# Buffering of the normalized-activation tiles shared by the attention and first feed-forward stages of a two-layer gated cross-attention kernel

A Trainium2 kernel in Tile, reviewed for correctness before it was run.

## The reference

~~~python
import numpy as np
import jax
import jax.numpy as jnp
def _softmax(x, axis=-1):
    return jax.nn.softmax(x, axis=axis)
def _gelu(x):
    return jax.nn.gelu(x, approximate=True)
def _silu(x):
    return jax.nn.silu(x)
def _sigmoid(x):
    return jax.nn.sigmoid(x)
def _layernorm(x, axis=-1, eps=1e-05):
    m = jnp.mean(x, axis=axis, keepdims=True)
    v = jnp.var(x, axis=axis, keepdims=True)
    return (x - m) / jnp.sqrt(v + eps)
def _scatter_add(tgt, idx, src, axis=0):
    return tgt.at[idx].add(src)
def _segment_sum(src, seg, n):
    return jax.ops.segment_sum(src, seg, n)
kernel_name = 'mk_flamingo_gated_d2_seqx_r4_0fbf85'
def setup_inputs(seed: int=0):
    np.random.seed(seed)
    _w = jnp.asarray
    def _rec_inputs():
        import jax
        import jax.numpy as jnp
        _rk = jax.random.key(seed)
        x = 7.22e-05 + 1 * jax.random.normal(jax.random.fold_in(_rk, 1), (4, 512, 256), jnp.float32)
        _lenS = 512 - jax.random.randint(jax.random.fold_in(_rk, 7), (4,), 0, max(1, 512 // 4) + 1, jnp.int32)
        _lenS2 = 512 - jax.random.randint(jax.random.fold_in(_rk, 8), (4,), 0, max(1, 512 // 4) + 1, jnp.int32)
        _ctx_1024P = jax.random.normal(jax.random.fold_in(_rk, 11), (4, 16, 256), jnp.float32)
        _ctx_1024c = jax.random.dirichlet(jax.random.fold_in(_rk, 511), 0.3 * jnp.ones((16,), jnp.float32), (4, 512))
        _ctx_1024t = jnp.einsum('bsk,bkd->bsd', _ctx_1024c, _ctx_1024P)
        _ctx_1024t = _ctx_1024t * jax.lax.rsqrt(jnp.mean(jnp.square(_ctx_1024t)) + 1e-12) * 0.953939
        ctx_1024 = 4.13588e-05 + 0.999923 * (_ctx_1024t + 0.3 * jax.random.normal(jax.random.fold_in(_rk, 611), (4, 512, 256), jnp.float32))
        _g = jax.random.normal(jax.random.fold_in(_rk, 9001), (2, 2), jnp.float32)
        _g = jnp.sign(_g) * jnp.maximum(jnp.abs(_g), 1.0) + (_g == 0) * 1.0
        g_xattn = _g[0]
        g_ffn = _g[1]
        return (x, ctx_1024, g_xattn, g_ffn)
    x, ctx_1024, g_xattn, g_ffn = _rec_inputs()
    def _L0_xattn_setup():
        import jax, jax.numpy as jnp
        import numpy as np
        import math
        D_MODEL = 256
        N_HEADS = 16
        D_K = D_MODEL // N_HEADS
        B, L = (4, 512)
        def _heads(x):
            b, l, _ = x.shape
            return x.reshape(b, l, N_HEADS, D_K).transpose(0, 2, 1, 3)
        key = jax.random.key(seed)
        ks = jax.random.split(key, 11)
        s = 1.0 / math.sqrt(D_MODEL)
        inp = {'queries': jax.random.normal(ks[0], (B, L, D_MODEL), jnp.float32), 'keys': jax.random.normal(ks[1], (B, L, D_MODEL), jnp.float32), 'values': jax.random.normal(ks[2], (B, L, D_MODEL), jnp.float32), 'Wq': jax.random.normal(ks[3], (D_MODEL, D_MODEL), jnp.float32) * s, 'bq': jax.random.normal(ks[4], (D_MODEL,), jnp.float32) * s, 'Wk': jax.random.normal(ks[5], (D_MODEL, D_MODEL), jnp.float32) * s, 'bk': jax.random.normal(ks[6], (D_MODEL,), jnp.float32) * s, 'Wv': jax.random.normal(ks[7], (D_MODEL, D_MODEL), jnp.float32) * s, 'bv': jax.random.normal(ks[8], (D_MODEL,), jnp.float32) * s, 'Wo': jax.random.normal(ks[9], (D_MODEL, D_MODEL), jnp.float32) * s, 'bo': jax.random.normal(ks[10], (D_MODEL,), jnp.float32) * s}
        return inp
    _L0_xattn_all = _L0_xattn_setup()
    _L0_xattn_in = {k: v for k, v in _L0_xattn_all.items() if k in ('Wq', 'bq', 'Wk', 'bk', 'Wv', 'bv', 'Wo', 'bo')}
    del _L0_xattn_all
    def _L0_ffn_setup():
        import jax, jax.numpy as jnp
        import numpy as np
        EPS = 1e-05
        def _quantize(W):
            gamma = jnp.mean(jnp.abs(W))
            return jnp.clip(jnp.round(W / (gamma + EPS)), -1.0, 1.0)
        key = jax.random.key(seed)
        k_x, k_w1, k_b1, k_w2, k_b2 = jax.random.split(key, 5)
        n_embd = 256
        d_ff = 4 * n_embd
        B, S = (4, 1024)
        bound1 = 1.0 / np.sqrt(n_embd)
        bound2 = 1.0 / np.sqrt(d_ff)
        x = jax.random.normal(k_x, (B, S, n_embd), dtype=jnp.float32)
        W1 = jax.random.uniform(k_w1, (d_ff, n_embd), jnp.float32, -bound1, bound1)
        b1 = jax.random.uniform(k_b1, (d_ff,), jnp.float32, -bound1, bound1)
        W2 = jax.random.uniform(k_w2, (n_embd, d_ff), jnp.float32, -bound2, bound2)
        b2 = jax.random.uniform(k_b2, (n_embd,), jnp.float32, -bound2, bound2)
        return {'x': x, 'W1': W1, 'b1': b1, 'W2': W2, 'b2': b2}
    _L0_ffn_all = _L0_ffn_setup()
    _L0_ffn_in = {k: v for k, v in _L0_ffn_all.items() if k in ('W1', 'b1', 'W2', 'b2')}
    del _L0_ffn_all
    def _L1_xattn_setup():
        import jax, jax.numpy as jnp
        import numpy as np
        BETA = 256
        NUM_HEADS = 16
        NORM = (BETA // NUM_HEADS) ** (-0.5)
        key = jax.random.key(seed)
        ks = jax.random.split(key, 6)
        B, N = (4, 512)
        D_in_q = D_in_k = D_in_v = 256
        D_out_k = D_out_v = 256
        q = jax.random.normal(ks[0], (B, N, D_in_q), dtype=jnp.float32)
        k = jax.random.normal(ks[1], (B, N, D_in_k), dtype=jnp.float32)
        v = jax.random.normal(ks[2], (B, N, D_in_v), dtype=jnp.float32)
        Wq = jax.random.normal(ks[3], (D_out_k, D_in_q), dtype=jnp.float32) * D_in_q ** (-0.5)
        Wk = jax.random.normal(ks[4], (D_out_k, D_in_k), dtype=jnp.float32) * D_in_k ** (-0.5)
        Wv = jax.random.normal(ks[5], (D_out_v, D_in_v), dtype=jnp.float32) * D_in_v ** (-0.5)
        return {'q': q, 'k': k, 'v': v, 'Wq': Wq, 'Wk': Wk, 'Wv': Wv}
    _L1_xattn_all = _L1_xattn_setup()
    _L1_xattn_in = {k: v for k, v in _L1_xattn_all.items() if k in ('Wq', 'Wk', 'Wv')}
    del _L1_xattn_all
    def _L1_ffn_setup():
        import jax, jax.numpy as jnp
        import numpy as np
        H = 256
        I = 1024
        E = 4
        LN_EPS = 1e-12
        def _layer_norm(x, gamma, beta, eps=LN_EPS):
            mu = jnp.mean(x, axis=-1, keepdims=True)
            var = jnp.mean(jnp.square(x - mu), axis=-1, keepdims=True)
            return (x - mu) * jax.lax.rsqrt(var + eps) * gamma + beta
        key = jax.random.key(seed)
        ks = jax.random.split(key, 8)
        B, S = (4, 128)
        scale = 0.02
        return {'hidden_states': jax.random.normal(ks[0], (B, S, H), jnp.float32), 'W_router': jax.random.normal(ks[1], (H, E), jnp.float32) * scale, 'W1': jax.random.normal(ks[2], (E, H, I), jnp.float32) * scale, 'b1': jax.random.normal(ks[3], (E, I), jnp.float32) * scale, 'Wo': jax.random.normal(ks[4], (I, H), jnp.float32) * scale, 'bo': jax.random.normal(ks[5], (H,), jnp.float32) * scale, 'ln_gamma': jnp.ones((H,), jnp.float32), 'ln_beta': jnp.zeros((H,), jnp.float32)}
    _L1_ffn_all = _L1_ffn_setup()
    _L1_ffn_in = {k: v for k, v in _L1_ffn_all.items() if k in ('W_router', 'W1', 'b1', 'Wo', 'bo', 'ln_gamma', 'ln_beta')}
    del _L1_ffn_all
    return {'x': x, 'ctx_1024': ctx_1024, 'g_xattn': g_xattn, 'g_ffn': g_ffn, 'L0_xattn_Wq': _L0_xattn_in['Wq'], 'L0_xattn_bq': _L0_xattn_in['bq'], 'L0_xattn_Wk': _L0_xattn_in['Wk'], 'L0_xattn_bk': _L0_xattn_in['bk'], 'L0_xattn_Wv': _L0_xattn_in['Wv'], 'L0_xattn_bv': _L0_xattn_in['bv'], 'L0_xattn_Wo': _L0_xattn_in['Wo'], 'L0_xattn_bo': _L0_xattn_in['bo'], 'L0_ffn_W1': _L0_ffn_in['W1'], 'L0_ffn_b1': _L0_ffn_in['b1'], 'L0_ffn_W2': _L0_ffn_in['W2'], 'L0_ffn_b2': _L0_ffn_in['b2'], 'L1_xattn_Wq': _L1_xattn_in['Wq'], 'L1_xattn_Wk': _L1_xattn_in['Wk'], 'L1_xattn_Wv': _L1_xattn_in['Wv'], 'L1_ffn_W_router': _L1_ffn_in['W_router'], 'L1_ffn_W1': _L1_ffn_in['W1'], 'L1_ffn_b1': _L1_ffn_in['b1'], 'L1_ffn_Wo': _L1_ffn_in['Wo'], 'L1_ffn_bo': _L1_ffn_in['bo'], 'L1_ffn_ln_gamma': _L1_ffn_in['ln_gamma'], 'L1_ffn_ln_beta': _L1_ffn_in['ln_beta']}
def reference(x, ctx_1024, g_xattn, g_ffn, L0_xattn_Wq, L0_xattn_bq, L0_xattn_Wk, L0_xattn_bk, L0_xattn_Wv, L0_xattn_bv, L0_xattn_Wo, L0_xattn_bo, L0_ffn_W1, L0_ffn_b1, L0_ffn_W2, L0_ffn_b2, L1_xattn_Wq, L1_xattn_Wk, L1_xattn_Wv, L1_ffn_W_router, L1_ffn_W1, L1_ffn_b1, L1_ffn_Wo, L1_ffn_bo, L1_ffn_ln_gamma, L1_ffn_ln_beta):
    import jax
    import jax.numpy as jnp
    def _L0_xattn_ref(queries, keys, values, Wq, bq, Wk, bk, Wv, bv, Wo, bo):
        import jax, jax.numpy as jnp
        import numpy as np
        import math
        D_MODEL = 256
        N_HEADS = 16
        D_K = D_MODEL // N_HEADS
        B, L = (4, 512)
        def _heads(x):
            b, l, _ = x.shape
            return x.reshape(b, l, N_HEADS, D_K).transpose(0, 2, 1, 3)
        Q = _heads(queries @ Wq.T + bq)
        K = _heads(keys @ Wk.T + bk)
        V = _heads(values @ Wv.T + bv)
        scores = jnp.einsum('bhqd,bhkd->bhqk', Q, K) / math.sqrt(D_K)
        t = jnp.arange(L, dtype=scores.dtype)
        time_bias = -0.1 * jnp.abs(t[None, :] - t[:, None])
        attn = jax.nn.softmax(scores + time_bias[None, None], axis=-1)
        out = jnp.einsum('bhqk,bhkd->bhqd', attn, V)
        out = out.transpose(0, 2, 1, 3).reshape(queries.shape[0], L, D_MODEL)
        return out @ Wo.T + bo
    def _L0_ffn_ref(x, W1, b1, W2, b2):
        import jax, jax.numpy as jnp
        import numpy as np
        EPS = 1e-05
        def _quantize(W):
            gamma = jnp.mean(jnp.abs(W))
            return jnp.clip(jnp.round(W / (gamma + EPS)), -1.0, 1.0)
        Wq1 = _quantize(W1)
        Wq2 = _quantize(W2)
        h = jax.nn.relu(jnp.einsum('bsd,fd->bsf', x, Wq1) + b1)
        out = jnp.einsum('bsf,df->bsd', h, Wq2) + b2
        return out
    def _L1_xattn_ref(q, k, v, Wq, Wk, Wv):
        import jax, jax.numpy as jnp
        import numpy as np
        BETA = 256
        NUM_HEADS = 16
        NORM = (BETA // NUM_HEADS) ** (-0.5)
        qp = jax.nn.relu(jnp.einsum('bnd,od->bno', q, Wq))
        kp = jax.nn.relu(jnp.einsum('bnd,od->bno', k, Wk))
        vp = jax.nn.relu(jnp.einsum('bnd,od->bno', v, Wv))
        B, N, D = qp.shape
        dh = D // NUM_HEADS
        qh = qp.reshape(B, N, NUM_HEADS, dh)
        kh = kp.reshape(B, N, NUM_HEADS, dh)
        vh = vp.reshape(B, N, NUM_HEADS, vp.shape[-1] // NUM_HEADS)
        E = NORM * jnp.einsum('bqhd,bkhd->bhqk', qh, kh)
        A = jax.nn.softmax(E, axis=-1)
        out = jnp.einsum('bhqk,bkhd->bqhd', A, vh)
        return out.reshape(B, N, -1)
    def _L1_ffn_ref(hidden_states, W_router, W1, b1, Wo, bo, ln_gamma, ln_beta):
        import jax, jax.numpy as jnp
        import numpy as np
        H = 256
        I = 1024
        E = 4
        LN_EPS = 1e-12
        def _layer_norm(x, gamma, beta, eps=LN_EPS):
            mu = jnp.mean(x, axis=-1, keepdims=True)
            var = jnp.mean(jnp.square(x - mu), axis=-1, keepdims=True)
            return (x - mu) * jax.lax.rsqrt(var + eps) * gamma + beta
        B, S, _ = hidden_states.shape
        x = hidden_states.reshape(-1, H)
        logits = x @ W_router
        expert_idx = jnp.argmax(logits, axis=-1)
        h = jnp.einsum('th,ehi->tei', x, W1) + b1
        h = jax.nn.gelu(h, approximate=False)
        onehot = jax.nn.one_hot(expert_idx, E, dtype=x.dtype)
        intermediate = jnp.einsum('te,tei->ti', onehot, h)
        y = intermediate @ Wo + bo + x
        y = _layer_norm(y, ln_gamma, ln_beta)
        return y.reshape(B, S, H)
    x = x + jnp.tanh(g_xattn[0]) * _L0_xattn_ref(_layernorm(x, axis=-1), ctx_1024, ctx_1024, L0_xattn_Wq, L0_xattn_bq, L0_xattn_Wk, L0_xattn_bk, L0_xattn_Wv, L0_xattn_bv, L0_xattn_Wo, L0_xattn_bo)
    x = x + jnp.tanh(g_ffn[0]) * _L0_ffn_ref(_layernorm(x, axis=-1), L0_ffn_W1, L0_ffn_b1, L0_ffn_W2, L0_ffn_b2)
    x = x + jnp.tanh(g_xattn[1]) * _L1_xattn_ref(_layernorm(x, axis=-1), ctx_1024, ctx_1024, L1_xattn_Wq, L1_xattn_Wk, L1_xattn_Wv)
    x = x + jnp.tanh(g_ffn[1]) * _L1_ffn_ref(_layernorm(x, axis=-1), L1_ffn_W_router, L1_ffn_W1, L1_ffn_b1, L1_ffn_Wo, L1_ffn_bo, L1_ffn_ln_gamma, L1_ffn_ln_beta)
    return x
_drawn_inputs = setup_inputs
def setup_inputs(seed=0):
    import zlib
    import numpy as np
    out = dict(_drawn_inputs(seed))
    spreads = {'g_ffn': (-1.0, 0.6), 'L1_ffn_ln_gamma': (1.0, 0.6), 'L1_ffn_ln_beta': (0.0, 2.0)}
    factors = {'L0_xattn_bq': 5.359,
     'L0_xattn_bk': 64.0,
     'L0_ffn_b1': 23.049,
     'L0_ffn_b2': 64.0,
     'L1_xattn_Wq': 8.0,
     'L1_xattn_Wk': 8.0,
     'L1_xattn_Wv': 8.0,
     'L1_ffn_W_router': 64.0,
     'L1_ffn_W1': 64.0,
     'L1_ffn_b1': 64.0,
     'L1_ffn_Wo': 64.0,
     'L1_ffn_bo': 64.0}
    for name, (base, spread) in spreads.items():
        noise = np.random.default_rng([zlib.crc32(name.encode()), seed]).standard_normal(out[name].shape)
        drawn = base * np.exp(spread * noise) if base else spread * noise
        out[name] = jnp.asarray(drawn.astype(out[name].dtype))
    for name, factor in factors.items():
        out[name] = (out[name] * factor).astype(out[name].dtype)
    return out
~~~

## The kernel before

This version deadlocked:

~~~text
DeadlockException: Deadlock detected!
Tile xn_a1_0_2674 (needed by I-2697, InstTensorScalarPtr from kernel.py::198) is waiting for a slot of tag 'xn' of pool 'att' (bufs=1); all of that tag's slots are held by xn_f0_1_2543.
If the tiles on a line above must be live at the same time, raise bufs= for their tag or give some of them another tag.
  line 606, in kernel: with tile.TileContext(nc) as tc:
~~~

~~~python
from contextlib import ExitStack
import numpy as np
import concourse.bass as bass
import concourse.tile as tile
from concourse import mybir
from concourse.bass import ts
from concourse.masks import make_identity
from concourse._compat import with_exitstack
F32 = mybir.dt.float32
AF = mybir.ActivationFunctionType
ALU = mybir.AluOpType
AX = mybir.AxisListType
PSUM = bass.MemoryType.PSUM
ET = mybir.EngineType
P = 128
B, S, D = 4, 512, 256
H, DK = 16, 16
NT = S // P
NC = D // P
HG = 4
HP = 32
VW = DK + 1
FF, NF = 1024, 8
NE = 4
SCALE = 1.0 / np.sqrt(DK)
DECAY = 0.1
AHEAD = 5
SPARE = (DK, 0)
@with_exitstack
def flamingo_kernel(ctx: ExitStack, tc: tile.TileContext, t: dict, out: bass.AP):
    nc = tc.nc
    ctx.enter_context(
        tc.manual_schedule(engines={ET.PE, ET.DVE, ET.Activation, ET.Pool})
    )
    const = ctx.enter_context(tc.tile_pool(name="const", bufs=1))
    wts = ctx.enter_context(tc.tile_pool(name="wts", bufs=1))
    sml = ctx.enter_context(tc.tile_pool(name="sml", bufs=4))
    ps = ctx.enter_context(tc.tile_pool(name="ps", bufs=7, space=PSUM))
    pso = ctx.enter_context(tc.tile_pool(name="pso", bufs=1, space=PSUM))
    def bank_psum(name):
        return ps.tile([P, 512], F32, tag="bank", name=name)
    x = [const.tile([P, NT, D], F32, tag=f"x{b}", name=f"x{b}") for b in range(B)]
    cT = [const.tile([P, NC, S], F32, tag=f"cT{b}", name=f"cT{b}") for b in range(B)]
    def load_batch(b):
        nc.sync.dma_start(out=x[b], in_=t["x"][b].rearrange("(n p) d -> p n d", p=P))
        nc.scalar.dma_start(out=cT[b], in_=t["ctxT"][b].rearrange("(c p) s -> p c s", p=P))
    def load_attn(layer):
        got = []
        for src in ("wq", "wk", "wv"):
            w = const.tile([P, NC, D], F32, tag=f"{src}{layer}", name=f"{src}{layer}")
            nc.sync.dma_start(out=w, in_=t[f"{src}{layer}"].rearrange("(c p) f -> p c f", p=P))
            got.append(w)
        return got
    load_batch(0)
    attn_w = [load_attn(0)]
    qkb = const.tile([P, 2, NC], F32, tag="qkb", name="qkb")
    nc.scalar.dma_start(out=qkb, in_=t["qkb"].rearrange("r p t -> p r t"))
    half = const.tile([P, 2], F32, tag="half", name="half")
    nc.scalar.dma_start(out=half, in_=t["half"])
    ext = const.tile([P, 2, 2, NT], F32, tag="ext", name="ext")
    nc.scalar.dma_start(out=ext, in_=t["ext"])
    rows = const.tile([P, 6, D], F32, tag="rows", name="rows")
    nc.scalar.dma_start(out=rows, in_=t["rows"].partition_broadcast(P))
    bv0, bo0, b20, bo1, gam1, bet1 = (rows[:, i, :] for i in range(6))
    gates = const.tile([P, 4], F32, tag="gates", name="gates")
    nc.scalar.dma_start(out=gates, in_=t["gates"].partition_broadcast(P))
    wo0 = const.tile([P, NC, D], F32, tag="wo0", name="wo0")
    nc.scalar.dma_start(out=wo0, in_=t["wo0"].rearrange("(c p) f -> p c f", p=P))
    b10 = const.tile([P, NF], F32, tag="b10", name="b10")
    nc.scalar.dma_start(out=b10, in_=t["b10"])
    for b in range(1, B):
        load_batch(b)
    wff = wts.tile([P, 4 * FF], F32, tag="wff", name="wff")
    w1q = wff[:, 0 : 2 * FF].rearrange("p (c f) -> p c f", c=NC)
    w2q = wff[:, 2 * FF : 4 * FF].rearrange("p (c f) -> p c f", c=NF)
    nc.sync.dma_start(out=w1q, in_=t["w10"].rearrange("(c p) f -> p c f", p=P))
    nc.sync.dma_start(out=w2q, in_=t["w20"].rearrange("(c p) f -> p c f", p=P))
    attn_w.append(load_attn(1))
    wr = const.tile([P, NC, NE], F32, tag="wr", name="wr")
    nc.scalar.dma_start(out=wr, in_=t["wr"].rearrange("(c p) e -> p c e", p=P))
    b1e = const.tile([NE, FF], F32, tag="b1e", name="b1e")
    nc.scalar.dma_start(out=b1e, in_=t["b1e"])
    wo1 = const.tile([P, NF, D], F32, tag="wo1", name="wo1")
    nc.sync.dma_start(out=wo1, in_=t["wo1"].rearrange("(c p) f -> p c f", p=P))
    ident = const.tile([P, P], F32, tag="ident", name="ident")
    make_identity(nc, ident)
    ones = const.tile([P, P], F32, tag="ones", name="ones")
    nc.gpsimd.memset(ones, 1.0)
    power = const.tile([P, NT], F32, tag="power", name="power")
    nc.gpsimd.memset(power, -0.5)
    pick = const.tile([NE, NE, P], F32, tag="pick", name="pick")
    for e in range(NE):
        nc.vector.tensor_copy(pick[:, e, :], ident[:NE, e : e + 1].to_broadcast([NE, P]))
    order = const.tile([P, NT, NE], F32, tag="order", name="order")
    for e in range(NE):
        nc.gpsimd.memset(order[:, :, e : e + 1], float(NE - e))
    tg = const.tile([P, 4], F32, tag="tg", name="tg")
    nc.scalar.activation(tg, gates, AF.Tanh)
    gx0, gx1, gf0, gf1 = (tg[:, i : i + 1] for i in range(4))
    dec = const.tile([P, P], F32, tag="dec", name="dec")
    nc.gpsimd.iota(
        dec, pattern=[[1, P]], base=0, channel_multiplier=-1, allow_small_or_imprecise_dtypes=True
    )
    nc.scalar.activation(dec, dec, AF.Abs)
    nc.scalar.activation(dec, dec, AF.Exp, scale=-DECAY)
    for row, g in ((bo0, gx0), (b20, gf0), (gam1, gf1), (bet1, gf1)):
        nc.vector.tensor_scalar_mul(row, row, g)
    att = tc.tile_pool(name="att", bufs=2)
    act = att.__enter__()
    kpos = act.tile([P, S], F32, tag="p", name="kpos", bufs=6)
    nc.gpsimd.iota(
        kpos, pattern=[[1, S]], base=0, channel_multiplier=0, allow_small_or_imprecise_dtypes=True
    )
    bqk = const.tile([P, 2, NC, 2], F32, tag="bqk", name="bqk")
    for i in range(2):
        for e in range(2):
            nc.vector.tensor_scalar_mul(bqk[:, i, :, e], qkb[:, i, :], half[:, e : e + 1])
    kext = []
    for tt in range(NC):
        kext.append([])
        for e in range(2):
            kx = act.tile([P, S], F32, tag=f"kx{tt}{e}", name=f"kx{tt}{e}", bufs=1)
            beta = sml.tile([P, NT], F32, tag="beta", name=f"beta{tt}{e}")
            nc.vector.tensor_scalar(beta, ext[:, e, 1, :], bqk[:, 1, tt, e : e + 1], None, ALU.add)
            for kt in range(NT):
                nc.vector.tensor_scalar(
                    kx[:, ts(kt, P)], kpos[:, ts(kt, P)], ext[:, e, 0, kt : kt + 1],
                    beta[:, kt : kt + 1], ALU.mult, ALU.add,
                )
            kext[tt].append(kx)
    kone = const.tile([P, 2], F32, tag="kone", name="kone")
    nc.gpsimd.memset(kone, 1.0)
    nc.vector.tensor_tensor(kone, kone, half, ALU.subtract)
    VC = H * VW + HP - VW
    v_sb = []
    for i in range(2):
        v = act.tile([P, NT, VC + 1], F32, tag=f"v{i}", name=f"v{i}", bufs=1)
        nc.gpsimd.memset(v, 0.0)
        vh = v[:, :, 0 : H * VW].rearrange("p n (h w) -> p n h w", w=VW)
        for n in range(NT):
            nc.gpsimd.memset(vh[:, n, :, DK : DK + 1], 1.0)
        v_sb.append((v, vh))
    tok = sml.tile([P, NT], F32, tag="tokpos", name="tokpos", bufs=1)
    nc.gpsimd.iota(
        tok, pattern=[[-P, NT]], base=0, channel_multiplier=-1, allow_small_or_imprecise_dtypes=True
    )
    m_sb = []
    for layer in range(2):
        m_sb.append([])
        for e in range(2):
            m = act.tile([P, NT, HG, HP], F32, tag=f"m{layer}{e}", name=f"m{layer}{e}", bufs=1)
            nc.gpsimd.memset(m, 0.0)
            if layer == 0:
                for n in range(NT):
                    r = SPARE[e] + 1 + n
                    nc.gpsimd.memset(m[:, n, :, r : r + 1], -1.0)
                    nc.vector.tensor_copy(
                        m[:, n, :, r + NT : r + NT + 1],
                        tok[:, n : n + 1].unsqueeze(1).to_broadcast([P, HG, 1]),
                    )
            m_sb[layer].append(m)
    def quantize(flat, name):
        thr = sml.tile([P, 2], F32, tag="qthr", name=f"qthr_{name}")
        part = sml.tile([P, 1], F32, tag="qpart", name=f"qpart_{name}")
        def total():
            nc.vector.tensor_reduce(part, flat, AX.X, ALU.add, apply_absolute_value=True)
        def limits():
            tot = bank_psum(f"qtot_{name}")
            nc.tensor.matmul(tot[:, 0:1], lhsT=ones, rhs=part, start=True, stop=True)
            mean = sml.tile([P, 1], F32, tag="qmean", name=f"qmean_{name}")
            nc.vector.tensor_scalar(mean, tot[:, 0:1], 1.0 / (D * FF), 1e-5, ALU.mult, ALU.add)
            nc.vector.tensor_scalar(thr[:, 0:1], mean, 0.5, None, ALU.mult)
            nc.vector.tensor_scalar(thr[:, 1:2], mean, -0.5, None, ALU.mult)
        def piece(i):
            def run():
                w = flat[:, ts(i, 512)]
                neg = act.tile([P, 512], F32, tag="neg", name=f"neg_{name}{i}", bufs=1)
                nc.vector.tensor_scalar(neg, w, thr[:, 1:2], None, ALU.is_lt)
                nc.vector.scalar_tensor_tensor(w, w, thr[:, 0:1], neg, ALU.is_gt, ALU.subtract)
            return run
        return [total, limits, *(piece(i) for i in range(4))]
    def layernorm(src, dst, eps, name):
        mv = sml.tile([P, NT, 2], F32, tag="mv", name=f"mv_{name}")
        for n in range(NT):
            st = sml.tile([P, 6], F32, tag="st", name=f"st_{name}{n}")
            nc.vector.bn_stats(st, src[:, n, :])
            nc.vector.bn_aggr(mv[:, n, :], st)
        var = sml.tile([P, NT], F32, tag="var", name=f"var_{name}")
        nc.gpsimd.tensor_scalar(var, mv[:, :, 1], eps, None, ALU.add)
        rstd = sml.tile([P, NT], F32, tag="rstd", name=f"rstd_{name}")
        nc.gpsimd.tensor_tensor(rstd, var, power, ALU.pow)
        fix = sml.tile([P, NT], F32, tag="fix", name=f"fix_{name}")
        nc.gpsimd.tensor_tensor(fix, rstd, rstd, ALU.mult)
        nc.gpsimd.tensor_tensor(fix, fix, var, ALU.mult)
        nc.gpsimd.tensor_scalar(fix, fix, -0.5, 1.5, ALU.mult, ALU.add)
        nc.gpsimd.tensor_tensor(rstd, rstd, fix, ALU.mult)
        for n in range(NT):
            nc.gpsimd.tensor_scalar(
                dst[:, n, :], src[:, n, :], mv[:, n, 0:1], rstd[:, n : n + 1], ALU.subtract, ALU.mult
            )
    def transposed(src, dst, c, name):
        pt = bank_psum(f"pt_{name}{c}")
        for n in range(NT):
            nc.tensor.transpose(pt[:, ts(n, P)], src[:, n, ts(c, P)], ident)
        nc.scalar.copy(dst[:, c, :], pt)
    def residual(b, n2, aT, chunks, w, g, name):
        py = []
        def half_of(i):
            def run():
                if i == 0:
                    py.append(bank_psum(f"py_{name}{n2}").rearrange("p (i d) -> p i d", i=2))
                n = 2 * n2 + i
                for c in range(chunks):
                    nc.tensor.matmul(
                        py[0][:, i, :], lhsT=aT[:, c, ts(n, P)], rhs=w[:, c, :],
                        start=(c == 0), stop=(c == chunks - 1),
                    )
                if i == 1:
                    xs = x[b][:, 2 * n2 : 2 * n2 + 2, :]
                    nc.vector.scalar_tensor_tensor(xs, py[0], g, xs, ALU.mult, ALU.add)
            return run
        return [half_of(0), half_of(1)]
    groups = [(layer, b, g // 2, g % 2) for layer in range(2) for b in range(B) for g in range(4)]
    xTs, qs, ks, q2s, pos, os_ = {}, {}, {}, {}, {}, {}
    ps_exp = {}
    def prepare(layer, b):
        nm = f"a{layer}_{b}"
        st = {}
        def norm():
            st["xn"] = act.tile([P, NT, D], F32, tag="xn", name=f"xn_{nm}", bufs=1)
            layernorm(x[b], st["xn"], 1e-5, nm)
        def turn(c):
            def run():
                if c == 0:
                    xTs[layer, b] = act.tile([P, NC, S], F32, tag="xT", name=f"xT_{nm}", bufs=3)
                transposed(st["xn"], xTs[layer, b], c, nm)
            return run
        def values(n2):
            def run():
                wv = attn_w[layer][2]
                vh = v_sb[b % 2][1]
                pv = bank_psum(f"pv{nm}{n2}").rearrange("p (i d) -> p i d", i=2)
                for i in range(2):
                    n = 2 * n2 + i
                    for c in range(NC):
                        nc.tensor.matmul(
                            pv[:, i, :], lhsT=cT[b][:, c, ts(n, P)], rhs=wv[:, c, :],
                            start=(c == 0), stop=(c == NC - 1),
                        )
                for i in range(2):
                    to = vh[:, 2 * n2 + i, :, 0:DK]
                    of = pv[:, i, :].rearrange("p (h d) -> p h d", d=DK)
                    if layer == 0:
                        nc.vector.tensor_tensor(to, of, bv0.rearrange("p (h d) -> p h d", d=DK), ALU.add)
                    else:
                        nc.scalar.activation(to, of, AF.Relu)
            return run
        return [norm, turn(0), turn(1), values(0), values(1)]
    def project(layer, b, tt):
        nm = f"{layer}_{b}{tt}"
        wq, wk, _ = attn_w[layer]
        def product(w, src, name):
            pp = bank_psum(f"{name}{nm}")
            for c in range(NC):
                nc.tensor.matmul(
                    pp, lhsT=w[:, c, ts(tt, P)], rhs=src[:, c, :], start=(c == 0), stop=(c == NC - 1)
                )
            return pp
        def queries():
            pq = product(wq, xTs[layer, b], "pq")
            for e in range(2):
                q = act.tile([P, S], F32, tag="q", name=f"q{nm}{e}", bufs=4)
                if layer == 0:
                    nc.scalar.activation(
                        q, pq, AF.Identity, bias=bqk[:, 0, tt, e : e + 1], scale=half[:, e : e + 1]
                    )
                else:
                    nc.scalar.activation(q, pq, AF.Relu, scale=half[:, e : e + 1])
                qs[layer, b, tt, e] = q
        def keys():
            pk = product(wk, cT[b], "pk")
            for e in range(2):
                k = act.tile([P, S], F32, tag="k", name=f"k{nm}{e}", bufs=5)
                if layer == 0:
                    nc.vector.scalar_tensor_tensor(
                        k, pk, half[:, e : e + 1], kext[tt][e], ALU.mult, ALU.add
                    )
                else:
                    nc.scalar.activation(
                        k, pk, AF.Relu, bias=kone[:, e : e + 1], scale=half[:, e : e + 1]
                    )
                ks[layer, b, tt, e] = k
        return [queries, keys]
    def score(out_, lhs, rhs, i, n):
        r = slice(i * HP, (i + 1) * HP)
        nc.tensor.matmul(out_, lhsT=lhs[r, ts(n, P)], rhs=rhs[r, :], start=True, stop=True)
    def maxima(v, i):
        g = groups[v // NT]
        n = v % NT
        pm = bank_psum(f"pm{v}{i}")
        score(pm, qs[g], ks[g], i, n)
        m = m_sb[g[0]][g[3]]
        nc.vector.tensor_reduce(m[:, n, i, SPARE[g[3]] : SPARE[g[3]] + 1], pm, AX.X, ALU.max)
    def shift(s):
        g = groups[s]
        m = m_sb[g[0]][g[3]]
        pm = bank_psum(f"pmT{s}")
        for n in range(NT):
            nc.tensor.transpose(pm[:, ts(n, P)], m[:, n].rearrange("p h w -> p (h w)"), ident)
        q2 = act.tile([P, S], F32, tag="q2", name=f"q2_{s}", bufs=2)
        nc.vector.tensor_tensor(q2, qs[g], pm, ALU.subtract)
        q2s[g] = q2
    def weights(u, pair):
        g = groups[u // NT]
        kt = u % NT
        p = act.tile([P, 2, S], F32, tag="p", name=f"p{u}{pair}", bufs=6)
        banks = []
        for i in range(2):
            psc = bank_psum(f"psc{u}{pair}{i}")
            score(psc, ks[g], q2s[g], 2 * pair + i, kt)
            banks.append(psc)
        for i in range(2):
            nc.scalar.activation(p[:, i, :], banks[i], AF.Exp, scale=SCALE)
        if g[0] == 0:
            d = p[:, :, ts(kt, P)]
            nc.gpsimd.tensor_tensor(d, d, dec.unsqueeze(1).to_broadcast([P, 2, P]), ALU.mult)
        ps_exp[u, pair] = p
    def weighted(u):
        layer, b, tt, e = groups[u // NT]
        kt = u % NT
        if kt == 0:
            pos[u // NT] = pso.tile([P, S], F32, tag="po", name=f"po{u // NT}")
        po = pos[u // NT]
        for i in range(HG):
            c0 = (8 * tt + 2 * i + e) * VW
            nc.tensor.matmul(
                po[i * HP : (i + 1) * HP, :], lhsT=v_sb[b % 2][0][:, kt, c0 : c0 + HP],
                rhs=ps_exp[u, i // 2][:, i % 2, :], start=(kt == 0), stop=(kt == NT - 1),
            )
    def finish(s):
        layer, b, tt, e = groups[s]
        st = {}
        def keep():
            st["oT"] = act.tile([P, S], F32, tag="oT", name=f"oT{s}", bufs=2)
            nc.scalar.copy(st["oT"], pos[s])
        def divide():
            pn = bank_psum(f"pn{s}")
            for n in range(NT):
                nc.tensor.transpose(pn[:, ts(n, P)], st["oT"][:, ts(n, P)], ident)
            pn = pn.rearrange("p (n h w) -> p n h w", h=HG, w=HP)
            rec = sml.tile([P, NT, HG], F32, tag="rec", name=f"rec{s}")
            nc.vector.reciprocal(rec, pn[:, :, :, DK])
            if layer == 1:
                nc.vector.tensor_scalar_mul(rec, rec, gx1)
            if (tt, e) == (0, 0):
                os_[layer, b] = act.tile([P, NT, D], F32, tag="o", name=f"o{layer}_{b}", bufs=2)
            ov = os_[layer, b].rearrange("p n (t i e d) -> p n t i e d", t=NC, i=HG, e=2)
            nc.vector.tensor_tensor(
                ov[:, :, tt, :, e, :], pn[:, :, :, 0:DK],
                rec.unsqueeze(3).to_broadcast([P, NT, HG, DK]), ALU.mult,
            )
            if layer == 1 and (tt, e) == (1, 1):
                nc.gpsimd.tensor_tensor(x[b], x[b], os_[layer, b], ALU.add)
        return keep, divide
    def ffn0(b):
        st = {}
        def turn_o(c):
            def run():
                if c == 0:
                    st["oT"] = act.tile([P, NC, S], F32, tag="xT", name=f"oTT{b}", bufs=3)
                    nc.gpsimd.tensor_tensor(
                        x[b], x[b], bo0.unsqueeze(1).to_broadcast([P, NT, D]), ALU.add
                    )
                transposed(os_[0, b], st["oT"], c, f"o{b}")
            return run
        def late(k, n2, *args):
            def run():
                if (args[-1], n2) not in st:
                    st[args[-1], n2] = residual(b, n2, st[args[0]], *args[1:])
                st[args[-1], n2][k]()
            return run
        def norm():
            st["xn"] = act.tile([P, NT, D], F32, tag="xn", name=f"xn_f0_{b}", bufs=1)
            layernorm(x[b], st["xn"], 1e-5, f"f0_{b}")
            nc.gpsimd.tensor_tensor(
                x[b], x[b], b20.unsqueeze(1).to_broadcast([P, NT, D]), ALU.add
            )
        def turn(c):
            def run():
                if c == 0:
                    st["xT"] = act.tile([P, NC, S], F32, tag="xT", name=f"xTf0_{b}", bufs=3)
                transposed(st["xn"], st["xT"], c, f"f0_{b}")
            return run
        def hidden(f):
            def run():
                if f == 0:
                    st["h"] = act.tile([P, NF, S], F32, tag="h", name=f"h{b}", bufs=1)
                ph = bank_psum(f"ph{b}{f}")
                for c in range(NC):
                    nc.tensor.matmul(
                        ph, lhsT=w1q[:, c, ts(f, P)], rhs=st["xT"][:, c, :],
                        start=(c == 0), stop=(c == NC - 1),
                    )
                nc.scalar.activation(st["h"][:, f, :], ph, AF.Relu, bias=b10[:, f : f + 1])
            return run
        nothing = lambda: None
        return [
            turn_o(0), turn_o(1),
            *(late(k, n2, "oT", NC, wo0, gx0, f"wo{b}") for n2 in range(2) for k in range(2)),
            norm, nothing, nothing, nothing,
            turn(0), turn(1),
            *(hidden(f) for f in range(NF)),
            *(late(k, n2, "h", NF, w2q, gf0, f"f0{b}") for n2 in range(2) for k in range(2)),
        ]
    n_units = len(groups) * NT
    places: dict[tuple[int, int], list] = {}
    def place(jobs, first, last):
        for k, job in enumerate(jobs):
            at = int(2 * (first + (k + 0.5) * (last - first) / len(jobs)))
            places.setdefault((at // 2, at % 2), []).append(job)
    for s in range(len(groups)):
        places.setdefault((NT * s - 1, 0), []).append(lambda s=s: shift(s))
        keep, divide = finish(s)
        places.setdefault((NT * s + NT, 0), []).append(keep)
        places.setdefault((NT * s + NT + 1, 0), []).append(divide)
    for layer in range(2):
        for b in range(B):
            first = 4 * NT * (B * layer + b)
            if first:
                norm, *rest = prepare(layer, b)
                place([norm], first - 15, first - 14)
                place(rest, first - 12, first - 9)
                place(project(layer, b, 0), first - 8, first - 6)
            place(project(layer, b, 1), first, first + 2)
    place(quantize(wff[:, 0 : 2 * FF], "w1"), 4, 10)
    place(quantize(wff[:, 2 * FF : 4 * FF], "w2"), 10, 16)
    for b, (first, last) in enumerate(((18, 42), (42, 62), (62, 80), (80, 96))):
        place(ffn0(b), first, last)
    for job in prepare(0, 0) + project(0, 0, 0):
        job()
    for u in range(-AHEAD, n_units + 2):
        v = u + AHEAD
        for pair in range(2):
            if v < n_units:
                maxima(v, 2 * pair)
                maxima(v, 2 * pair + 1)
            if 0 <= u < n_units:
                weights(u, 1 - pair)
            if pair == 0 and 1 <= u <= n_units:
                weighted(u - 1)
            for job in places.pop((u, pair), ()):
                job()
    assert not places, sorted(places)
    att.__exit__(None, None, None)
    act = ctx.enter_context(tc.tile_pool(name="moe", bufs=2))
    w1e = act.tile([P, NE, NC, FF], F32, tag="w1e", name="w1e", bufs=1)
    for e in range(NE):
        nc.sync.dma_start(out=w1e[:, e], in_=t["w1e"][e].rearrange("(c p) f -> p c f", p=P))
    def route(b):
        st = {}
        def norm():
            st["xn"] = act.tile([P, NT, D], F32, tag="xn", name=f"xn_f1_{b}")
            layernorm(x[b], st["xn"], 1e-5, f"f1_{b}")
            nc.gpsimd.tensor_tensor(
                x[b], x[b], bet1.unsqueeze(1).to_broadcast([P, NT, D]), ALU.add
            )
        def turn(c):
            def run():
                if c == 0:
                    st["xT"] = act.tile([P, NC, S], F32, tag="xT", name=f"xTf1_{b}")
                transposed(st["xn"], st["xT"], c, f"f1_{b}")
            return run
        def logits():
            plg = bank_psum(f"plg{b}")[:, 0 : NT * NE].rearrange("p (n e) -> p n e", e=NE)
            for n in range(NT):
                for c in range(NC):
                    nc.tensor.matmul(
                        plg[:, n, :], lhsT=st["xT"][:, c, ts(n, P)], rhs=wr[:, c, :],
                        start=(c == 0), stop=(c == NC - 1),
                    )
            top = sml.tile([P, NT], F32, tag="top", name=f"top{b}")
            nc.vector.tensor_reduce(top, plg, AX.X, ALU.max)
            oh = sml.tile([P, NT, NE], F32, tag="oh", name=f"oh{b}")
            nc.vector.tensor_tensor(oh, plg, top.unsqueeze(2).to_broadcast([P, NT, NE]), ALU.is_ge)
            nc.vector.tensor_tensor(oh, oh, order, ALU.mult)
            nc.vector.tensor_reduce(top, oh, AX.X, ALU.max)
            nc.vector.tensor_tensor(oh, oh, top.unsqueeze(2).to_broadcast([P, NT, NE]), ALU.is_equal)
            st["oh"] = oh
        def turn_oh():
            poh = bank_psum(f"poh{b}")
            for n in range(NT):
                nc.tensor.transpose(poh[:NE, ts(n, P)], st["oh"][:, n, :], ident)
            st["ohT"] = sml.tile([NE, S], F32, tag="ohT", name=f"ohT{b}", bufs=2)
            nc.scalar.copy(st["ohT"], poh[:NE, :])
        def masked(e):
            def run():
                if e == 0:
                    st["xm"] = act.tile([P, NE, NC, S], F32, tag="xm", name=f"xm{b}")
                pe = bank_psum(f"pe{b}{e}")
                nc.tensor.matmul(pe, lhsT=pick[:, e, :], rhs=st["ohT"], start=True, stop=True)
                for c in range(NC):
                    nc.vector.tensor_tensor(st["xm"][:, e, c, :], st["xT"][:, c, :], pe, ALU.mult)
                if e == 0:
                    nc.gpsimd.tensor_tensor(
                        st["xn"], st["xn"], bo1.unsqueeze(1).to_broadcast([P, NT, D]), ALU.add
                    )
            return run
        return st, [norm, turn(0), turn(1), logits, turn_oh, *(masked(e) for e in range(NE))]
    def experts(b, st, meanwhile):
        meanwhile = list(meanwhile)
        def other():
            if meanwhile:
                meanwhile.pop(0)()
        a = act.tile([P, NF, S], F32, tag="a", name=f"a{b}", bufs=1)
        other()
        for f in range(NF):
            ph = bank_psum(f"pg{b}{f}")
            for e in range(NE):
                for c in range(NC):
                    nc.tensor.matmul(
                        ph, lhsT=w1e[:, e, c, ts(f, P)], rhs=st["xm"][:, e, c, :],
                        start=(e == 0 and c == 0), stop=False,
                    )
            nc.tensor.matmul(ph, lhsT=b1e[:, ts(f, P)], rhs=st["ohT"], start=False, stop=True)
            nc.scalar.activation(a[:, f, :], ph, AF.Gelu)
            other()
        y = act.tile([P, NT, D], F32, tag="y", name=f"y{b}")
        for n2 in range(NT // 2):
            py = bank_psum(f"pyf1_{b}{n2}").rearrange("p (i d) -> p i d", i=2)
            for i in range(2):
                n = 2 * n2 + i
                for f in range(NF):
                    nc.tensor.matmul(
                        py[:, i, :], lhsT=a[:, f, ts(n, P)], rhs=wo1[:, f, :],
                        start=(f == 0), stop=(f == NF - 1),
                    )
            sl = slice(2 * n2, 2 * n2 + 2)
            nc.vector.tensor_tensor(y[:, sl, :], py, st["xn"][:, sl, :], ALU.add)
            other()
        layernorm(y, y, 1e-12, f"y{b}")
        for n in range(NT):
            nc.vector.tensor_tensor(y[:, n, :], y[:, n, :], gam1, ALU.mult)
            nc.vector.tensor_tensor(y[:, n, :], y[:, n, :], x[b][:, n, :], ALU.add)
            nc.sync.dma_start(out=out[b, ts(n, P), :], in_=y[:, n, :])
    st, jobs = route(0)
    for job in jobs:
        job()
    for b in range(B):
        following = route(b + 1) if b + 1 < B else (None, [])
        experts(b, st, following[1])
        st = following[0]
def _extra_rows():
    o = np.zeros((HG, HP, 2, 2, NT), np.float32)
    for e in range(2):
        o[:, SPARE[e], e, 1, :] = 1.0
        for n in range(NT):
            for kt in range(NT):
                o[:, SPARE[e] + 1 + n, e, 0, kt] = DECAY / SCALE * np.sign(n - kt)
                o[:, SPARE[e] + 1 + NT + n, e, 1, kt] = -DECAY / SCALE * np.sign(n - kt)
    return o.reshape(P, 2, 2, NT)
def _halves():
    o = np.zeros((HG, 2, DK, 2), np.float32)
    for e in range(2):
        o[:, e, :, e] = 1.0
    return o.reshape(P, 2)
def kernel(**inputs):
    import concourse.bacc as _bacc
    from concourse.bass_utils import run_bass_kernel_spmd as _run
    i = {name: np.asarray(v) for name, v in inputs.items()}
    a = {
        "x": i["x"],
        "ctxT": i["ctx_1024"].transpose(0, 2, 1),
        "wq0": i["L0_xattn_Wq"].T,
        "wk0": i["L0_xattn_Wk"].T,
        "wv0": i["L0_xattn_Wv"].T,
        "wo0": i["L0_xattn_Wo"].T,
        "wq1": i["L1_xattn_Wq"].T,
        "wk1": i["L1_xattn_Wk"].T,
        "wv1": i["L1_xattn_Wv"].T,
        "qkb": np.stack(
            [i["L0_xattn_bq"].reshape(NC, P).T, i["L0_xattn_bk"].reshape(NC, P).T]
        ),
        "half": _halves(),
        "ext": _extra_rows(),
        "rows": np.stack(
            [
                i["L0_xattn_bv"], i["L0_xattn_bo"], i["L0_ffn_b2"],
                i["L1_ffn_bo"], i["L1_ffn_ln_gamma"], i["L1_ffn_ln_beta"],
            ]
        ),
        "gates": np.concatenate([i["g_xattn"], i["g_ffn"]]),
        "w10": i["L0_ffn_W1"].T,
        "b10": i["L0_ffn_b1"].reshape(NF, P).T,
        "w20": i["L0_ffn_W2"].T,
        "wr": i["L1_ffn_W_router"],
        "w1e": i["L1_ffn_W1"],
        "b1e": i["L1_ffn_b1"],
        "wo1": i["L1_ffn_Wo"],
    }
    nc = _bacc.Bacc("TRN2", target_bir_lowering=False, num_devices=1)
    arrays, aps = {}, {}
    for name, v in a.items():
        arrays[f"in_{name}_dram"] = np.ascontiguousarray(v)
        aps[name] = nc.dram_tensor(f"in_{name}_dram", v.shape, F32, kind="ExternalInput").ap()
    out = nc.dram_tensor("out_dram", (B, S, D), F32, kind="ExternalOutput").ap()
    with tile.TileContext(nc) as tc:
        flamingo_kernel(tc, aps, out)
    r = _run(nc, [arrays], core_ids=[0])
    return r.results[0]["out_dram"]
~~~

## The change

The kernel interleaves attention groups with the next batch's layernorm, transposes and projections, and with layer 0's feed-forward stage, all in a hand-written engine order. Normalized activations of both kinds of stage share the tag `xn` of pool `att`. The change gives that tag two slots, so that an attention layernorm can write its tile while the feed-forward tile still waits for its transposes. The rest of the schedule stays as it was.

~~~diff
--- before.py
+++ after.py
@@ -226,9 +226,9 @@
     def prepare(layer, b):
         nm = f"a{layer}_{b}"
         st = {}
         def norm():
-            st["xn"] = act.tile([P, NT, D], F32, tag="xn", name=f"xn_{nm}", bufs=1)
+            st["xn"] = act.tile([P, NT, D], F32, tag="xn", name=f"xn_{nm}", bufs=2)
             layernorm(x[b], st["xn"], 1e-5, nm)
         def turn(c):
             def run():
                 if c == 0:
@@ -379,9 +379,9 @@
                     st[args[-1], n2] = residual(b, n2, st[args[0]], *args[1:])
                 st[args[-1], n2][k]()
             return run
         def norm():
-            st["xn"] = act.tile([P, NT, D], F32, tag="xn", name=f"xn_f0_{b}", bufs=1)
+            st["xn"] = act.tile([P, NT, D], F32, tag="xn", name=f"xn_f0_{b}", bufs=2)
             layernorm(x[b], st["xn"], 1e-5, f"f0_{b}")
             nc.gpsimd.tensor_tensor(
                 x[b], x[b], b20.unsqueeze(1).to_broadcast([P, NT, D]), ALU.add
             )
~~~

## The check

The check is the build for the chip, then a run in the instruction-level simulator with its race detector on. The run must end, and the outputs must be finite and agree with the reference within bounds. The ways it can end:

A. it passes
B. a data race: two accesses to the same memory (SBUF, PSUM or DRAM) that nothing orders, a PSUM bank conflict among them
C. a semaphore race: a wait that different increments can meet, or an increment or clear that is not ordered with a wait and can change what the wait sees
D. deadlock or hang: instructions wait on each other for ever, whether the build finds the cycle, the simulator stops, or the run times out
E. NaN or inf turns up in an output or on the way
F. wrong values: finite, but they differ from the reference by more than the check allows
G. a read of memory that was never written or still holds another tile's data, or an access out of bounds
H. the build refuses the kernel: no space, an operand or instruction that the hardware rules do not allow, or a check of the builder such as low-precision accumulation
I. the chip stops the program with an error

## The review, before the run

**Slot cycle on `xn`.** `ffn0(1)` spreads 24 jobs over units 42 to 62, a step of 0.833. Its `norm` falls at 47.4 and its two `turn` jobs at 50.75 and 51.6. `prepare(1, 0)` has its `norm` at 49.5 and its turns at 52.4 and 53.1. With one slot, Pool stops at 49.5 for a release that PE gives only at 51.6. PE meanwhile needs Pool's `dec` products for `weighted`, so the two wait on each other.

With two slots, the live ranges are:
- f0_1 47.4–51.6 and a1_0 49.5–53.1
- a1_1 65.5–69.1 and f0_2 66.9–70.6
- a1_2 81.5–85.1 and f0_3 84.3–87.7

Never more than two overlap, so this cycle is gone.

**Other tags in the same order.**
- `xT` (3): oTT2 starts at 62.4, after xTf0_1 ends at 58.3. a1_1 starts at 68.4, after a1_0 ends near 64.5. Safe.
- `o` (2): layer 0 batch 3 starts at 53, after batch 1's last transpose at about 43. Layer 1 batch 0 starts at 69, after batch 2's at 63. Safe.
- `h` (1): h0's last read is near 41.5 and h1's first write is at 52.4. Safe.
- `k` (5) and `q` (4): at most four tiles of each are live. Safe.
- PSUM: seven `bank` slots plus one `po` fill the eight banks. The change does not touch them.

**Space in SBUF.** This is the doubtful place. The counts are bytes per partition.

`const`:
- `x` 16384, `cT` 16384, six attention weights 12288
- `rows` 6144, `wo0` 2048, `b1e` 4096, `wo1` 8192
- `ident`, `ones` and `dec` 1536, `pick` 2048
- small tiles about 416
- Sum 69536.

`wts`: `wff` 16384.

`sml`: `ohT` 2 × 2048, plus small tags of about 1824. Sum 5920. The pool stays open from start to end, so `ohT` counts while `att` is open.

`att`:
- `p` 6 × 4096 = 24576
- four `kx` 8192
- two `v` of 4 × 288 × 4, 9216
- four `m` 8192
- `neg` 2048
- `xn` 2 × 4096 = 8192
- `xT` 12288
- `q` 8192, `k` 10240
- `q2` 4096, `oT` 4096
- `o` 8192
- `h` 16384
- Sum 123904.

The total is 69536 + 16384 + 5920 + 123904 = 215744. The Trainium skill's SBUF page gives 224 KiB active per partition, less 16 KiB for DMA descriptor scratch. That leaves about 208 KiB, or 212992 bytes.

The new version is over by 2752. Dropping all padding of small tiles saves about 800 bytes and still leaves it about 1950 over. With one `xn` slot the total was 211648, which fitted with 1344 to spare. That margin is smaller than one more `q` or `k` tile, so the earlier version was already packed to the limit. The diff frees nothing in exchange for its 4096 bytes.

The `moe` pool opens only after `att.__exit__` and needs 106496, so it does not add to this peak. The layout escapes only if `sml`'s late tags (`ohT`, `oh`, `top`, 4480 bytes) took no room while `att` is open. `sml` is opened before `att` and never closed, and it gains tags after `att` opens. It therefore has to be sized whole.

**Data and numerics.** Both `xn` tiles are fully written by `layernorm` before `transposed` reads them. Shapes and dtypes are unchanged. `x[b]` is read by the layer 1 layernorm after the feed-forward residual in unit order. Nothing in the arithmetic changes.

**Least trust.** `tag="xn", ... bufs=2` in `prepare` and `ffn0`, set against the room left for pool `att`.

A 10%, B 2%, C 1%, D 5%, E 1%, F 2%, G 1%, H 77%, I 1%.

Forecast: H.

## The result

The version was refused by the build.

~~~text
ValueError: Not enough space for pool "att" with 121 kb per partition, max_allocated=0 in MemoryType.SB. There was 118.15625 kb per partition left
  Pool allocated at kernel.py:109
  line 607, in kernel: flamingo_kernel(tc, aps, out)
~~~

## The repair

A later version passed the same check. Against the failing version:

~~~diff
--- before.py
+++ after.py
@@ -107,7 +107,7 @@
         nc.vector.tensor_scalar_mul(row, row, g)
     att = tc.tile_pool(name="att", bufs=2)
     act = att.__enter__()
-    kpos = act.tile([P, S], F32, tag="p", name="kpos", bufs=6)
+    kpos = act.tile([P, S], F32, tag="p", name="kpos", bufs=5)
     nc.gpsimd.iota(
         kpos, pattern=[[1, S]], base=0, channel_multiplier=0, allow_small_or_imprecise_dtypes=True
     )
@@ -313,7 +313,7 @@
     def weights(u, pair):
         g = groups[u // NT]
         kt = u % NT
-        p = act.tile([P, 2, S], F32, tag="p", name=f"p{u}{pair}", bufs=6)
+        p = act.tile([P, 2, S], F32, tag="p", name=f"p{u}{pair}", bufs=5)
         banks = []
         for i in range(2):
             psc = bank_psum(f"psc{u}{pair}{i}")
~~~

## Which parts matter

Each of these was run through the same check:

- only the part of the repair at lines 110 to 110 (from `kpos = act.tile([P, S], F32, tag="p", name="kpos", bufs=6)`) of the failing version: was refused by the build ("AssertionError: In a pool, same tags must have the same bufs, align_bytes and offset, but bufs 6 != 5 or align_bytes 32 != 32 or offset None != None for p /   line 607, in kernel: flamingo_kernel(tc, aps, out) /   line 448, in flamingo_kernel: weights(u, 1 - pair)")
- only the part of the repair at lines 316 to 316 (from `p = act.tile([P, 2, S], F32, tag="p", name=f"p{u}{pair}", bufs=6)`) of the failing version: was refused by the build ("AssertionError: In a pool, same tags must have the same bufs, align_bytes and offset, but bufs 5 != 6 or align_bytes 32 != 32 or offset None != None for p /   line 607, in kernel: flamingo_kernel(tc, aps, out) /   line 448, in flamingo_kernel: weights(u, 1 - pair)")

## Why

The build stops on SBUF space, before any schedule is made. The traceback is at line 607, the `flamingo_kernel(tc, aps, out)` call. The earlier deadlock came from line 606, the `with tile.TileContext(nc) as tc:` statement, which schedules on exit. This build never got that far.

**The lines at fault.** The two changed lines, `tag="xn", ... bufs=2` in `prepare` and in `ffn0`, give one shared tag a second slot. A slot is `NT * D` floats per partition: 4 × 256 × 4 = 4096 bytes, or 4 kb.

**The arithmetic.** Bytes per partition in pool `att`, each tag as slots times size:
- `p` 6 × 4096 = 24576
- four `kx` 8192, two `v` 9216, four `m` 8192, `neg` 2048
- `xn` 2 × 4096 = 8192
- `xT` 3 × 4096 = 12288, `q` 8192, `k` 10240, `q2` 4096, `oT` 4096, `o` 8192
- `h` 16384

The sum is 123904, exactly the message's "121 kb". The message gives 118.15625 kb left, or 120992 bytes, so the pool is 2912 bytes too large. With one `xn` slot it needs 117 kb, which fits with 1184 bytes to spare. That agrees with the earlier version, whose build got as far as the scheduler.

If the limit is the 208 KiB of the Trainium skill's SBUF page (212992), then 92000 bytes were already taken. The tiles of `const`, `wts` and `sml` add up to about 91840. That includes 4480 for `ohT`, `oh` and `top`, which first appear after `att` closes. Without those 4480 bytes about 122.5 kb would have been left and `att` would have fitted. So `sml` appears to be sized whole.

**What the second slot was for.** In code order, batch 1's feed-forward `norm` writes `xn_f0_1` at unit 47. Layer 1's `norm` for batch 0 asks for `xn_a1_0` at unit 49, and the feed-forward transposes that free the first tile come at units 50 and 51. With one slot, the attention layernorm waited for a tile whose last readers stood later in the fixed order. Two slots suit that order. The shortage is a second matter, opened by paying for the slot without giving anything up.

**The repair.** Both changed lines set tag `p` from 6 slots to 5: the `kpos` tile and the tile in `weights`. The tag is sized to its larger tile, `[P, 2, S]`, 4096 bytes, so one slot returns exactly what the second `xn` slot took. `att` goes back to 117 kb.

The runs of parts show that neither line works alone: each is refused with "same tags must have the same bufs". The builder's rule about a shared tag makes them a pair, so the part runs do not measure the saving line by line.

This cures the fault and does not just silence the check. The bytes really fit, and the repaired version passed with `xn` still at two slots, so the deadlock is gone too. Five slots are enough by the code order. `weights(u, 1)` is issued before `weighted(u - 1)`, so at most three `p` tiles must live at once: both of unit u − 1 and one of unit u.

**Not settled.**
- If the limit is 212992 bytes, 160 bytes of the space taken are not located by the sum above.
- The meaning of `max_allocated=0` is not shown.
- Whether the sixth `p` slot bought any speed was not run.
- Giving up 2912 bytes or more elsewhere would also fit by the arithmetic (not run).

## On a chip

No program exists to reach a chip, because the build refuses the layout. The message does not print the limit; the sums above put it within 160 bytes of a real one on the Trainium skill's SBUF page: 224 KiB per partition less 16 KiB for DMA descriptor scratch. What would happen if tiles ran about 2.8 KiB into that scratch is not shown by anything above.

## The review in hindsight

The review was right, in letter and in cause. The deciding step was to add up every tag of `att` after closing the slot question. Its 123904 bytes is exactly the tool's 121 kb.

It also saw that `sml` stays open and "has to be sized whole", so that `ohT`, `oh` and `top` count while `att` is open. That step decided the sign: without those 4480 bytes its own total would have been 211264, under the limit.

The estimate of the shortage was 2752 bytes against an actual 2912. The gap of 160 bytes lies outside `att`, in the space taken by the other pools or in the limit itself, and its place is unknown. It changed nothing in the forecast.

The slot trace for `xn` also held: the repaired version keeps two slots and passes. The review kept two questions apart, whether the deadlock is gone and whether the slot fits. That is why a correct cure for the first did not lead it to forecast a pass.

## What to carry to other kernels

When a slot is added to cure a deadlock, multiply the new slot by its tile size and add up the whole pool against the space left; here 4 kb was asked where about 1.2 kb was free. Count every pool open at the time, including tags of a long-lived pool that are first used after the tight pool has closed. When paying with a slot of another tag, find how many of its tiles must live at once in code order, and change every `tile()` call of that tag, since the builder refuses different `bufs` for one tag.
